# A change to a kernel

A Trainium2 kernel in raw Bass. Each change is traced through the code before it is run; then its result is given, and at the end why.

## The inputs

From the reference program:

~~~python
kernel_name = 'mk_perceiver_d2_seqx_r8_ce5e40'
~~~

The reference program's inputs, by name, type and shape:

~~~text
x: float32 [8, 64, 256]
ctx_2048: float32 [8, 128, 256]
L0_xattn_Wq: float32 [256, 256]
L0_xattn_bq: float32 [256]
L0_xattn_Wkv: float32 [256, 512]
L0_xattn_bkv: float32 [512]
L0_xattn_Wp: float32 [256, 256]
L0_xattn_bp: float32 [256]
L0_attn_Wq: float32 [256, 2048]
L0_attn_Wk: float32 [256, 2048]
L0_attn_Wv: float32 [256, 2048]
L0_attn_Wo: float32 [2048, 256]
L0_attn_lambda_init: float32 [16]
L0_ffn_w_gate: float32 [256, 8]
L0_ffn_w_gate_up: float32 [8, 256, 256]
L0_ffn_w_down: float32 [8, 128, 256]
L0_ffn_w_sh_gate_up: float32 [256, 1024]
L0_ffn_w_sh_down: float32 [512, 256]
L1_xattn_q_w: float32 [256, 2048]
L1_xattn_q_b: float32 [2048]
L1_xattn_k_w: float32 [256, 2048]
L1_xattn_k_b: float32 [2048]
L1_xattn_v_w: float32 [256, 2048]
L1_xattn_v_b: float32 [2048]
L1_xattn_ki_w: float32 [256, 2048]
L1_xattn_ki_b: float32 [2048]
L1_xattn_vi_w: float32 [256, 2048]
L1_xattn_vi_b: float32 [2048]
L1_xattn_o_w: float32 [2048, 256]
L1_xattn_o_b: float32 [256]
L1_xattn_nq_s: float32 [2048]
L1_xattn_nkt_s: float32 [2048]
L1_xattn_nki_s: float32 [2048]
L1_attn_W_latent: float32 [256, 128]
L1_attn_b_latent: float32 [128]
L1_attn_W_d: float32 [256, 2048]
L1_attn_b_d: float32 [2048]
L1_attn_W_proj: float32 [2048, 256]
L1_attn_b_proj: float32 [256]
L1_ffn_Wg: float32 [8, 256]
L1_ffn_w1: float32 [8, 704, 256]
L1_ffn_w3: float32 [8, 704, 256]
L1_ffn_w2: float32 [8, 256, 704]
~~~

## The kernel

This version passes the check below. Parts that the changes do not touch are left out, as marked.

~~~python
from contextlib import ExitStack
import numpy as np
import concourse.bass as bass
from concourse import mybir
ALU = mybir.AluOpType
ACT = mybir.ActivationFunctionType
AX = mybir.AxisListType
F32 = mybir.dt.float32
F32R = mybir.dt.float32r
BF16 = mybir.dt.bfloat16
I16 = mybir.dt.int16
I32 = mybir.dt.int32
U32 = mybir.dt.uint32
P = 128
D = 256
C2 = D // P
B, T = 8, 64
NT = B * T // P
NTOK = B * T
S = 128
NKT = B
H = 16
HD0 = 16
HW = 64
HD = 128
E0, E1 = 8, 8
# ... lines 27 to 32 stand in the diff
PLACED = TILES - 2
ROUND = 12582912.0
LN255 = float(np.log(255.0))
RING = 4
# ... lines 37 to 48 left out
NROW = R_LAM + H
# ... lines 50 to 54 left out
    def up(self):
        self.n += 1
        return self.base + self.n
def build(nc, x_in, ctx_in, w_x0, w_l0a, w_l0f, w_l1p, w_l1x, w_l1a, w_l1f, gates, vecs, rows, ident_in, mask_in, rope_in, rotm_in, wl_in, out):
    with ExitStack() as top:
        def sem(name):
            return top.enter_context(nc.semaphore(name))
        def sb(name, shape, dt=F32, ctx=top):
            return ctx.enter_context(nc.sbuf_tensor(name, shape, dt))
        ps = top.enter_context(nc.psum_tensor("ps", [P, 8, 512], F32))
# ... lines 65 to 79 left out
        row = sb("row", [1, NROW])
# ... lines 81 to 83 left out
        gate = sb("gate", [P, 2, C2, 8])
# ... lines 85 to 88 left out
        xgt = sb("xgt", [P, 2, C2, P], ctx=mw)
        act_g = sb("act_g", [P, 2, WIDE], ctx=mw)
        hx = sb("hx", [P, WIDE], ctx=mw)
        hx_hi = sb("hx_hi", [P, 2, WIDE], F32R, mw)
        hx_lo = sb("hx_lo", [P, 2, WIDE], F32R, mw)
# ... lines 94 to 101 left out
        ctx = sb("ctx", [P, NKT, D])
        below = sb("below", [P, P], BF16)
        ones_bf = sb("ones_bf", [P, P], BF16)
        before = sb("before", [P, NT, 8], BF16)
# ... lines 106 to 112 stand in the diff
        mx = sb("mx", [P, 8])
        sm = sb("sm", [P, 8])
        rc = sb("rc", [P, 8])
# ... lines 116 to 140 left out
        x0 = {n: sem("x0_" + n) for n in (
            "wx_hi", "filled", "mm", "ke", "ve", "dve", "q2", "vr", "vq", "qrep", "kint", "kd", "k1", "kres", "k2", "krep", "idbf", "vti", "vi_t", "vi", "pta",
            "turn", "qkt", "s", "nm", "nb", "e", "pt", "pv", "rs", "out", "y", "at_t", "at_hi", "at_lo")}
        turned_in = [sem("x0_turned_in_%d" % r) for r in range(RING)]
        wv_loaded, wv_hi, wv_lo = sem("wv_loaded"), sem("wv_hi"), sem("wv_lo")
        l0 = {n: sem("l0_" + n) for n in ("lam", "q", "v", "qe", "ke", "ve", "s", "se", "dve", "sh", "e", "d", "t", "te", "pv", "ohi", "olo")}
        ff = {n: sem("ff_" + n) for n in ("lg", "dve", "shift", "e", "comb", "gates", "g", "sg", "h", "hhi", "hlo", "ev")}
        l1 = {n: sem("l1_" + n) for n in ("set", "sqq", "kst", "qst", "sqk", "acck", "accq", "accp", "ms", "var", "placed", "s", "se", "dve", "sh", "e", "p", "t", "te", "u", "uhi", "ulo", "ohi", "olo")}
        la = {n: sem("la_" + n) for n in ("wl", "tab", "kd", "km", "lt", "lte", "dve", "q", "qm", "qe", "s", "sh", "e", "p", "t", "te", "pv", "ohi", "olo")}
        again = {
# ... lines 151 to 160 stand in the diff
        def mo_at(name, n):
            return again[name][1] + n
# ... lines 163 to 187 left out
        def load_block(sp, n, k, m, src, stage, skip=0, first=False):
# ... lines 189 to 199 left out
        def load_first(sp, src, stage, skip=0):
            for u in range(2):
                load_block(sp, stage[0] + u, u, u, src, stage, skip, stage is L1A)
        def load_rest(sp, src, stage):
            first, count = stage[0], stage[1]
# ... lines 205 to 287 left out
        def half(k):
# ... lines 289 to 306 left out
        def ln_views(j, base=0):
            def of(buf):
# ... lines 309 to 351 left out
        def y_tile(t, o, w, first=False, final=False):
# ... lines 353 to 356 left out
        def y_add(o, w, first=False, final=False):
# ... lines 358 to 367 left out
        def flat(ap):
            return ap.rearrange("p a b -> p (a b)")
# ... lines 370 to 379 left out
        pt = sb("pt", [P, RING, B * S], BF16, m0)
# ... lines 381 to 390 left out
        vi = sb("vi", [P, NKT, D], BF16, m0)
        qkt = sb("qkt", [P, 2, NTOK + B * S], BF16, m0)
        ei = flat(kres[:]).bitcast(I16).rearrange("p (r n) -> p r n", r=RING)
        vf = acc[:].rearrange("p (c n) -> p c n", c=C2)
        nm = sb("nm", [P, 3], ctx=m0)
        nb = sb("nb", [P, 3], ctx=m0)
# ... lines 397 to 420 left out
        h_hi = sb("h_hi", [P, 2, 512], F32R, m2)
        h_lo = sb("h_lo", [P, 2, 512], F32R, m2)
# ... lines 423 to 428 left out
        sq = flat(soft[:])
        rk = flat(xn[:, 2:4, :]).rearrange("p (g k) -> p g k", g=4)
# ... lines 431 to 440 left out
        wk_lo = sb("wk_lo", [P, C2, 2, 2, T], F32R, m4)
        dtl = sb("dtl", [P, NT, P], ctx=m4)
# ... lines 443 to 450 stand in the diff
        og_hi = sb("og_hi", [P, 2, D], F32R, m5)
        og_lo = sb("og_lo", [P, 2, D], F32R, m5)
# ... lines 453 to 461 left out
        own_i = sb("own_i", [P, 2 * NT], I32, m5)
        own_tile = sb("own_tile", [P, 2 * NT], I32, m5)
        own_row = sb("own_row", [P, 2 * NT], I32, m5)
        in_tile = sb("in_tile", [P, 2 * NT, SLOTS], ctx=m5)
        token_v = sb("token_v", [P, 2 * NT, SLOTS], F32R, m5)
        tile_at = sb("tile_at", [P, SLOTS], ctx=m5)
        begun = sb("begun", [P, SLOTS, 8], ctx=m5)
        begun_sum = sb("begun_sum", [P, SLOTS], ctx=m5)
        expert_of = sb("expert_of", [P, SLOTS], I32, m5)
        gather_idx = sb("gather_idx", [P, SLOTS], U32, m5)
        scatter_idx = sb("scatter_idx", [P, SLOTS], U32, m5)
        unused = sb("unused", [P, SLOTS], ctx=m5)
# ... lines 474 to 477 left out
        weight_v = sb("weight_v", [P, 2 * NT, 2 * SLOTS], F32R, m5)
        slot_w = sb("slot_w", [P, SLOTS], ctx=m5)
# ... lines 480 to 486 stand in the diff
        sums_d = nc.dram_tensor("sums_d", (NTOK + P, D), F32)
        mu = ExitStack()
# ... lines 489 to 492 left out
        def setup_sync(sp):
            sp.dma_start(row[:], rows).then_inc(row_loaded, 16)
# ... lines 495 to 511 left out
        def setup_pool(pool):
# ... lines 513 to 518 left out
            nc.gpsimd.tensor_tensor(row_lo, row[:, 0:2 * D], row_hi.bitcast(F32), ALU.subtract).then_inc(row_lo_done, 1)
# ... lines 520 to 525 left out
        row_hi, row_lo, row_one = wa_hi[0:1, 0, 0:2 * D], wa_lo[0:1, 0, 0:2 * D], wa_hi[0:1, 1, 0:P]
# ... lines 527 to 531 left out
        def l0x_pe_before(pe):
# ... lines 533 to 584 left out
            for c in range(C2):
                pe.wait_ge(x0["ke"], c + 1)
# ... lines 587 to 597 left out
        def l0x_turn_values(pe, c):
            pe.wait_ge(x0["vti"], 2 * (c + 1))
            pe.wait_ge(x0["qkt"], (3, 6)[c])
            for k in range(NKT):
                last = nc.tensor.transpose(bank_bf(1)[:, k * P:(k + 1) * P], vti[:, c, k * P:(k + 1) * P], ident_bf[:])
            last.then_inc(x0["vi_t"], 1)
# ... lines 604 to 606 left out
        def l0x_turn(pe, pair, part):
            if pair and part:
                pe.wait_ge(x0["qkt"], 2 * pair + part)
            if pair == 1:
                pe.wait_ge(x0["qkt"], 2)
            if (pair, part) in ((1, 1), (3, 0)):
                pe.wait_ge(x0["vi"], pair // 2 + 1)
# ... lines 614 to 617 left out
            last.then_inc(x0["turn"], 1)
        ACT_CASTS = (61, 63)
        UNITS, CAST, VL, TURN, OUT = NT * H, 4, 7, (2, 4), 6
        def slot(m):
# ... lines 622 to 624 left out
        def l0x_pe_unit(pe, n):
            k, a, t, pair, u = n % 8, (n % 8) // 4, n % 4, n // 8, (n // 8) % 2
            if n < UNITS:
                if k == 0 and n:
                    pe.wait_ge(x0["qkt"], 2 * pair + 2)
# ... lines 630 to 633 left out
                for j in range(2):
                    if n == 0:
                        pe.wait_ge(x0["qkt"], j + 1)
# ... lines 637 to 639 left out
            if n >= VL:
# ... lines 641 to 643 left out
                if kp == 0 and q % 4 == 0:
                    pe.wait_ge(x0["vi"], q // 4 + 1)
                if n - VL in ACT_CASTS:
                    pe.wait_ge(x0["pta"], ACT_CASTS.index(n - VL) + 1)
                else:
                    pe.wait_ge(x0["pt"], n - VL + 1 - sum(m < n - VL for m in ACT_CASTS))
# ... lines 650 to 659 left out
        def l0x_out(pe, c, tiles):
            pe.wait_ge(x0["at_lo"], c + 1)
# ... lines 662 to 665 left out
        def l0x_pe(pe):
            l0x_pe_before(pe)
            for n in range(UNITS + VL):
# ... lines 669 to 671 left out
                if n == UNITS:
                    pe.wait_ge(x0["qkt"], H)
                    pe.wait_ge(x0["out"], H // 4)
                    l0x_turn_out(pe, 0)
                if n == UNITS + 1:
                    pe.wait_ge(consts, CONSTS)
                    pe.wait_ge(x0["e"], UNITS - 1)
                    nc.tensor.matmul(ps[:, 4, 0:H], ones[0:1, :], row[:, R_LAM:R_LAM + H], start=True, stop=True).then_inc(l0["lam"], 1)
# ... lines 680 to 696 left out
        def l0x_pool_units(pool):
            def unit(n):
# ... lines 699 to 702 left out
                nc.gpsimd.tensor_copy(pt[:, r, :], pti[:, r, :]).then_inc(x0["pt"], 1)
            def bias(n):
                col, b = 2 * (n // 8) + (n % 4) * H + n % 8 // 4, n % 3
                pool.wait_ge(x0["nm"], n + 1)
                if n >= 3:
                    pool.wait_ge(x0["e"], n - 2)
                nc.gpsimd.tensor_scalar(nb[:, b:b + 1], nm[:, b:b + 1], qs[:, col:col + 1], LN255, ALU.mult, ALU.add).then_inc(x0["nb"], 1)
# ... lines 710 to 712 left out
            for n in range(UNITS + CAST):
# ... lines 714 to 719 left out
                if n == 5:
                    pool.wait_ge(row_hi_done, 4)
                    nc.gpsimd.tensor_tensor(out_lo, row[:, R_BP:R_BP + D], out_hi.bitcast(F32), ALU.subtract).then_inc(row_lo_done, 1)
# ... lines 723 to 726 left out
        def l0x_sync(sp):
            for n in range(UNITS):
                r = n % RING
                sp.wait_ge(x0["e"], n + 1)
                if n >= RING:
                    sp.wait_ge(x0["pt"], n - RING + 1)
                sp.dma_start_transpose(pti[:, r, :].rearrange("p (k q) -> p k q", q=P), ei[:, r, :]).then_inc(turned_in[r], 16)
        def l0x_act(act):
# ... lines 735 to 737 left out
            nc.scalar.activation(row_hi, row[:, 0:2 * D], ACT.Copy).then_inc(row_hi_done, 1)
# ... lines 739 to 753 left out
            nc.scalar.activation(out_hi, row[:, R_BP:R_BP + D], ACT.Copy).then_inc(row_hi_done, 1)
            act.wait_ge(consts, CONSTS)
            act.wait_ge(set_up, SET_UP)
            def rounded(j):
                act.wait_ge(x0["ke"], j + 1)
                nc.scalar.activation(kf[:, 4 * j:4 * j + 4, :], kf[:, 4 * j:4 * j + 4, :], ACT.Identity, bias=rnd[:, 0:1]).then_inc(x0["kint"], 1)
            def values(c):
                act.wait_ge(x0["mm"], 4 + c)
                nc.scalar.activation(vf[:, c, :], flat(ps[:, V_BANK[c]:V_BANK[c] + 2, :]), ACT.Identity, bias=vec[:, XVB + c:XVB + c + 1]).then_inc(x0["ve"], 1)
# ... lines 763 to 776 left out
            for part in range(2):
                cols = slice(PART * P * part, min(PART * P * (part + 1), NTOK + B * S))
                act.wait_ge(x0["turn"], part + 1)
                nc.scalar.activation(qkt[:, 0, cols], turn_bank(0, part)[:, 0:cols.stop - cols.start], ACT.Copy).then_inc(x0["qkt"], 1)
            values(1)
            act.wait_ge(x0["vr"], 1)
            nc.scalar.activation(vf[:, 0, :], vf[:, 0, :], ACT.Identity, bias=rnd[:, 0:1], scale=vr[:, 0:1]).then_inc(x0["vq"], 1)
            def unit(n):
                k, pair, u = n % 8, n // 8, (n // 8) % 2
                act.wait_ge(x0["nb"], n + 1)
# ... lines 787 to 791 left out
                nc.scalar.activation(ei[:, n % RING, :], slot(n), ACT.Exp, bias=nb[:, n % 3:n % 3 + 1],
                                     scale=qs[:, col:col + 1], accum_out=sums[:, u, k:k + 1]).then_inc(x0["e"], 1)
            for n in range(UNITS):
                unit(n)
            for c in range(C2):
                act.wait_ge(x0["at_t"], c + 1)
                nc.scalar.activation(xt_hi[:, c, :], ps[:, 1 + c, :], ACT.Copy, scale=vs[:, c:c + 1]).then_inc(x0["at_hi"], 1)
                if c == 0:
                    act.wait_ge(l0["lam"], 1)
                    nc.scalar.activation(lam[:], ps[:, 4, 0:H], ACT.Exp, scale=-1.0).then_inc(l0["lam"], 1)
                    for m in ACT_CASTS:
                        act.wait_ge(turned_in[m % RING], (m // RING + 1) * 16)
                        act.wait_ge(x0["pv"], m - RING + 1)
                        nc.scalar.activation(pt[:, m % RING, :], pti[:, m % RING, :], ACT.Copy).then_inc(x0["pta"], 1)
                    hi_part(act, "a", 0, L0A[0], L0A)
                    value_hi(act, 0)
        def l0x_dve(dve):
# ... lines 809 to 847 left out
            def key_scaled(j):
                nc.vector.tensor_tensor(heads(kf, j), in_bank(K_BANK[j]), per_head(kr, j), ALU.mult).then_inc(x0["ke"], 1)
# ... lines 850 to 883 left out
            def turned(pair, part):
                cols = slice(PART * P * part, min(PART * P * (part + 1), NTOK + B * S))
                dve.wait_ge(x0["turn"], 2 * pair + part + 1)
                nc.vector.tensor_copy(qkt[:, pair % 2, cols], turn_bank(pair, part)[:, 0:cols.stop - cols.start]).then_inc(x0["qkt"], 1)
# ... lines 888 to 895 left out
            def unit(n):
                k, pair, u = n % 8, n // 8, (n // 8) % 2
                if n < UNITS:
                    dve.wait_ge(x0["s"], n + 1)
                    if n >= 3:
                        dve.wait_ge(x0["nb"], n - 2)
                    nc.vector.tensor_reduce(nm[:, n % 3:n % 3 + 1], slot(n), AX.X, ALU.max, negate=True).then_inc(x0["nm"], 1)
# ... lines 903 to 906 left out
            def low(c):
                dve.wait_ge(x0["at_hi"], c + 1)
                nc.vector.scalar_tensor_tensor(xt_lo[:, c, :], ps[:, 1 + c, :], vs[:, c:c + 1], xt_hi[:, c, :].bitcast(F32), ALU.mult, ALU.subtract).then_inc(x0["at_lo"], 1)
            value_max(0)
            value_scale(0)
            for n in range(UNITS + OUT + 1):
# ... lines 913 to 915 left out
                if n in VI_TURN:
                    k = VI_TURN.index(n)
                    dve.wait_ge(x0["vi_t"], k + 1)
                    nc.vector.tensor_copy(vi[:, :, k * P:(k + 1) * P], bank_bf(1).rearrange("p (k d) -> p k d", d=P)).then_inc(x0["vi"], 1)
# ... lines 920 to 981 left out
        def l0a_scores(pe, h, u):
            pe.wait_ge(l0["qe"], h + 1)
            pe.wait_ge(l0["ke"], h + 1)
# ... lines 985 to 991 left out
        def l0a_out(pe, h, u, first=False, final=False):
# ... lines 993 to 1091 left out
        def l0a_dve(dve):
# ... lines 1093 to 1106 left out
            def head(h, u):
# ... lines 1108 to 1127 left out
                nc.vector.tensor_scalar(rc[:, 4:8], rc[:, 4:8], lam[:, bass.ds(h, 1)], None, ALU.mult).then_inc(l0["dve"], 1)
# ... lines 1129 to 1194 left out
        def ffn_down(m, u, bank, r0, r1, first, final, closing=False):
# ... lines 1196 to 1202 left out
        def ffn_act(act, m, u):
# ... lines 1204 to 1206 left out
            nc.scalar.activation(sg[:, u, :], ps[:, 2 * u, :], ACT.Silu).then_inc(ff["sg"], 1)
        def ffn_act_hi(act, m, u, nb_used):
# ... lines 1209 to 1211 left out
            nc.scalar.activation(h_hi[:, u, :], hh[:, u, :], ACT.Copy).then_inc(ff["hhi"], 1)
        def ffn_dve(dve, n, m, u, routed=None):
# ... lines 1214 to 1221 left out
            nc.vector.tensor_tensor(h_lo[:, u, :], hh[:, u, :], h_hi[:, u, :].bitcast(F32), ALU.subtract).then_inc(ff["hlo"], 1)
# ... lines 1223 to 1260 left out
        def l0f_act(act):
# ... lines 1262 to 1264 left out
            def chunk(i, u):
# ... lines 1266 to 1277 left out
        def l0f_dve(dve):
            ln_dve(dve, 2, 4)
            nc.vector.memset(comb[:, 8:12, :], 1.0)
            def chunk(m, u):
# ... lines 1282 to 1356 left out
        def key_store(dve, m):
            bank = 2 + 2 * (m % 2)
            dve.wait_ge(used_of(m), block_of(m) + 1)
            nc.vector.tensor_scalar(row_of(kst, m), flat(ps[:, bank:bank + 2, :]), vec[:, KB + m:KB + m + 1], None, ALU.add).then_inc(l1["kst"], 1)
# ... lines 1361 to 1516 left out
        def l1x_act(act):
# ... lines 1518 to 1542 left out
            def outs(h, u):
# ... lines 1544 to 1546 left out
                nc.scalar.activation(ot_hi[:, u, 0, :], ps[:, VALUE_BANK[u], :], ACT.Identity, bias=vec[:, bass.ds(h + VB, 1)]).then_inc(l1["ohi"], 1)
# ... lines 1548 to 1577 left out
        def l1x_dve(dve):
# ... lines 1579 to 1590 left out
            def dispatch_tables():
                dve.wait_ge(mo["count"], mo_at("count", 4))
                nc.vector.tensor_copy(per_p[:, 0:1], idx_p[:, 0:1]).then_inc(mo["table"], 1)
                dve.wait_ge(mo["table"], mo_at("table", 1))
                nc.vector.tensor_scalar(idx_p[:, 1:2], idx_p[:, 0:1], 3, None, ALU.bitwise_and).then_inc(mo["table"], 1)
                dve.wait_ge(mo["table"], mo_at("table", 2))
                nc.vector.tensor_scalar(per_p[:, 1:2], idx_p[:, 1:2], float(P), 0.5, ALU.mult, ALU.add).then_inc(mo["table"], 1)
                nc.vector.tensor_scalar(per_p[:, 3:4], idx_p[:, 1:2], 0.0, None, ALU.is_equal).then_inc(mo["table"], 1)
# ... lines 1599 to 1606 stand in the diff
                if m == MS_AT + 2:
                    dispatch_tables()
                if m < H - 1:
# ... lines 1610 to 1612 left out
                if m == MS_AT + 1:
                    variance(slice(0, NKT), ps[:, 2, 0:NKT], 1)
# ... lines 1615 to 1618 left out
                if m == ONES_AT + 2:
                    dve.wait_ge(l1["ms"], 3)
                    for p in range(2):
                        r = slice(T * p, T * (p + 1))
                        last = nc.vector.tensor_copy(rk[r].rearrange("p (G e) k -> p G e k", e=2), ps[r, 4:6, :].rearrange("p G (q e k) -> p q G e k", q=2, e=2)[:, p])
                    last.then_inc(l1["placed"], 1)
            dve.wait_ge(l1["placed"], 1)
# ... lines 1626 to 1649 left out
            def outs(h, u):
                dve.wait_ge(l1["ohi"], h + 1)
                nc.vector.scalar_tensor_tensor(ot_lo[:, u, 0, :], ps[:, VALUE_BANK[u], :], vec[:, bass.ds(h + VB, 1)], ot_hi[:, u, 0, :].bitcast(F32), ALU.add, ALU.subtract).then_inc(l1["olo"], 1)
# ... lines 1653 to 1683 left out
            nc.vector.tensor_tensor(rk, rk, rms[:, NKT:NKT + NT].unsqueeze(2).broadcast_to([P, NT, S]), ALU.mult).then_inc(l1["placed"], 1)
            dve.wait_ge(l1["placed"], 2)
# ... lines 1686 to 1718 left out
        def l1a_scores(pe, j):
            pe.wait_ge(la["qe"], j + 1)
# ... lines 1721 to 1811 left out
        def l1a_act(act):
# ... lines 1813 to 1817 left out
            def table(k, n):
# ... lines 1819 to 1832 left out
            def turned(j):
                act.wait_ge(la["t"], j + 1)
                nc.scalar.activation(flat(dtl[:]), ps[:, 2, :], ACT.Copy).then_inc(la["te"], 1)
# ... lines 1836 to 1864 left out
        def l1a_dve(dve):
# ... lines 1866 to 1868 left out
            def keys():
# ... lines 1870 to 1874 left out
                nc.vector.tensor_tensor(flat(krot[:]), flat(krot[:]), flat(kodd[:]), ALU.add).then_inc(la["km"], 1)
# ... lines 1876 to 1878 left out
            def rotated(j):
                dve.wait_ge(la["qm"], 2 * j + 2)
                nc.vector.tensor_tensor(flat(qrot[:]), flat(qrot[:]), flat(qodd[:]), ALU.add).then_inc(la["qe"], 1)
# ... lines 1882 to 1918 left out
            outs(STEPS - 1, 1)
            close_y(dve, 4, (b_used, NA + H // 2))
# ... lines 1921 to 1930 stand in the diff
            for k in range(2):
                sp.wait_ge(ln_xn, 2 * 5 + k + 1)
                sp.dma_start(xn_d[k * 2 * P:(k + 1) * 2 * P].rearrange("(t p) d -> p t d", p=P), xn[:, 2 * k:2 * k + 2, :]).then_inc(xn_stored, 16)
            sp.wait_ge(mo["expert"], mo_at("expert", 1))
            for m in range(1, TILES):
                r = m % RAWS
                e = sp.value_load(expert_of[0:1, m:m + 1], min_val=0, max_val=E1 - 1)
                if m >= RAWS:
                    sp.wait_ge(mo["up"], mo_at("up", m - RAWS + 1))
# ... lines 1940 to 1947 stand in the diff
                sp.wait_ge(mo["total"], mo_at("total", k + 1))
                sp.dma_start(out[:, 2 * k:2 * k + 2, :], x[:, 2 * k:2 * k + 2, :]).then_inc(stored, 16)
            sp.wait_ge(stored, 32)
# ... lines 1951 to 1957 stand in the diff
                pe.wait_ge(ln_hi, 2 * 5 + k + 1)
                for t in half(k):
                    for c in range(C2):
                        last = nc.tensor.matmul(ps[:, 6, 8 * t:8 * t + 8], xt_full[:, c, t * P:(t + 1) * P], gate[:, 1, c, :], start=c == 0, stop=c == 1)
# ... lines 1962 to 1968 stand in the diff
                nc.tensor.matmul(ranks[:, t:NT, :], ones_bf[:], chosen[:, 0:NT - t, :], start=False, stop=False, skip_group_check=True)
            pe.wait_ge(mo["chosen"], mo_at("chosen", 2))
# ... lines 1971 to 1977 left out
            pe.wait_ge(mo["first_at"], mo_at("first_at", 1))
            for c in range(C2):
                for t in range(NT):
                    last = nc.tensor.matmul(ps[:, 4, c * P:(c + 1) * P], xn[:, t, c * P:(c + 1) * P], first_at[:, t, :], start=t == 0, stop=t == NT - 1)
            last.then_inc(mo["x_t"], 1)
            pe.wait_ge(mo["token_v"], mo_at("token_v", 1))
            for k in range(2):
                pe.wait_ge(mo["place"], mo_at("place", k + 1))
                for j in range(4 * k, 4 * k + 4):
                    last = nc.tensor.matmul(ps[:, 6, 0:SLOTS], place_j[:, j, :], token_v[:, j, :], start=j == 0, stop=j == 7)
            last.then_inc(mo["tokens"], 1)
            def slot_weights():
                pe.wait_ge(mo["weight_v"], mo_at("weight_v", 1))
                for j in range(8):
                    last = nc.tensor.matmul(ps[:, 7, 0:2 * SLOTS], place_j[:, j, :], weight_v[:, j, :], start=j == 0, stop=j == 7)
# ... lines 1993 to 1998 left out
                    last = nc.tensor.transpose(ps[:, 6, c * P:(c + 1) * P], xg[:, r, c * P:(c + 1) * P], ident[:])
                last.then_inc(mo["x_t"], 1)
# ... lines 2001 to 2015 stand in the diff
                pe.wait_ge(mo["dw_lo"], mo_at("dw_lo", m + 1))
                pe.wait_ge(mo["h_lo"], mo_at("h_lo", m + 1))
                if m:
                    pe.wait_ge(mo["scaled"], mo_at("scaled", m))
                for k in range(CHUNKS):
                    cols = slice(k * P, (k + 1) * P)
                    last = mm3(ps[:, 7, 0:D], (hx_hi[:, u, cols], hx_lo[:, u, cols]), (dw_hi[:, u, k, :], dw_lo[:, u, k, :]), k == 0, k == CHUNKS - 1)
                last.then_inc(mo["down"], 1)
            busy(pe, 2, 1)
            for m in range(TILES + 1):
                if m < TILES:
# ... lines 2027 to 2029 left out
                if m + 1 < TILES:
                    gathered(m + 1)
                if m and m < TILES:
                    down(m - 1)
            down_last(pe)
# ... lines 2035 to 2041 stand in the diff
            last.then_inc(mo["down"], 1)
        def rows_placed(pe, m):
            i = m - PLACED
            if i == 0:
                pe.wait_ge(mo["last_at"], mo_at("last_at", 2 * NT))
            pe.wait_ge(mo["scaled"], mo_at("scaled", m + 1))
            for t in range(NT):
                nc.tensor.matmul(last_rows(t // 2)[:, t % 2, :], last_at[:, i, t, :], og_hi[:, i, :], start=i == 0 and t % 2 == 0, stop=False, skip_group_check=True)
                last = nc.tensor.matmul(last_rows(t // 2)[:, t % 2, :], last_at[:, i, t, :], og_lo[:, i, :], start=False, stop=i == 1 and t % 2 == 1, skip_group_check=True)
                if i == 1 and t % 2 == 1:
                    last.then_inc(mo["placed"], 1)
        def last_rows(k):
            return ps[:, up_banks(LAST - 1) + k, :].rearrange("p (t d) -> p t d", t=2)
        def l1f_pool(pool):
            def gather(m):
# ... lines 2057 to 2059 left out
                nc.gpsimd.indirect_dma_start(xg[:, r, :], None, xn_d[:, :], bass.IndirectOffsetOnAxis(gather_idx[:, m:m + 1], 0)).then_inc(gather_landed[r], 16)
            def scatter(m):
# ... lines 2062 to 2066 left out
                nc.gpsimd.indirect_dma_start(sums_d[:, :], bass.IndirectOffsetOnAxis(scatter_idx[:, m:m + 1], 0), og[:, m % 2, :], None, compute_op=ALU.add).then_inc(added, 16)
# ... lines 2068 to 2073 left out
            for m in range(PLACED + 2):
                if m >= 2:
                    scatter(m - 2)
                if m + 3 < TILES:
                    gather(m + 3)
        def l1f_act(act):
            def x_copy(m):
                act.wait_ge(mo["x_t"], mo_at("x_t", m + 1))
                if m >= 2:
                    act.wait_ge(mo["up"], mo_at("up", m - 1))
                nc.scalar.activation(flat(xgt[:, m % 2, :, :]), ps[:, 6 if m else 4, 0:D], ACT.Copy).then_inc(mo["x_copied"], 1)
            def gate_of(m):
# ... lines 2086 to 2101 stand in the diff
                    act.wait_ge(mo["down"], mo_at("down", m - 1))
# ... lines 2103 to 2109 stand in the diff
            load_table(act, ACT.Silu)
            down_high(0)
            for j in range(2):
                act.wait_ge(ln_t, 2 * 5 + j + 1)
                nc.scalar.activation(xt_full[:, :, 2 * j * P:2 * (j + 1) * P].rearrange("p c (t n) -> p t c n", n=P), ln_views(j, 4)[0], ACT.Copy).then_inc(ln_hi, 1)
# ... lines 2115 to 2121 stand in the diff
                    x_copy(m + 1)
                if m < LAST:
                    h_high(m)
                if m + 1 < LAST:
                    down_high(m + 1)
            for m in (PLACED, LAST):
                act.wait_ge(mo["down"], mo_at("down", m + 1))
                nc.scalar.activation(og_hi[:, m - PLACED, :], ps[:, 7 if m < LAST else 6, 0:D], ACT.Copy, scale=slot_w[:, m:m + 1]).then_inc(mo["row_hi"], 1)
        def l1f_dve(dve):
# ... lines 2131 to 2137 stand in the diff
            nc.vector.tensor_copy(logit[:, :, 0:8], ps[:, 6, 0:8 * NT].rearrange("p (t e) -> p t e", t=NT)).then_inc(step, 1)
            dve.wait_ge(step, c.up())
            for t in range(NT):
# ... lines 2141 to 2156 left out
            nc.vector.tensor_scalar(over[:], ps[0:32, 6, 0:P], per_p[0:32, 1:2], None, ALU.is_gt).then_inc(mo["over"], 1)
# ... lines 2158 to 2164 left out
            nc.vector.tensor_tensor(own[:, 0, :], own[:, 2, :], own[:, 1, :], ALU.subtract).then_inc(step, 1)
            dve.wait_ge(step, c.up())
            nc.vector.tensor_scalar(own_i[:], flat(own[:, 0:2, :]), -1.0, None, ALU.add).then_inc(step, 1)
# ... lines 2168 to 2174 stand in the diff
            dve.wait_ge(step, c.up())
            nc.vector.tensor_scalar(expert_of[:], begun_sum[:], -1.0, None, ALU.add).then_inc(mo["expert"], 1)
            nc.vector.tensor_scalar(own_tile[:], own_i[:], 7, None, ALU.arith_shift_right).then_inc(step, 1)
            nc.vector.tensor_scalar(own_row[:], own_i[:], P - 1, None, ALU.bitwise_and).then_inc(step, 1)
            c.up()
            dve.wait_ge(step, c.up())
            def places(k):
                cols = slice(4 * k, 4 * k + 4)
                nc.vector.tensor_tensor(place_j[:, cols, :], count_j[:].unsqueeze(1).broadcast_to([P, 4, P]), own_row[:, cols].unsqueeze(2).broadcast_to([P, 4, P]), ALU.is_equal).then_inc(mo["place"], 1)
            places(0)
            nc.vector.tensor_tensor(in_tile[:], count_j[:, 0:SLOTS].unsqueeze(1).broadcast_to([P, 8, SLOTS]), own_tile[:].unsqueeze(2).broadcast_to([P, 8, SLOTS]), ALU.is_equal).then_inc(step, 1)
            dve.wait_ge(step, c.up())
            nc.vector.tensor_tensor(token_v[:], in_tile[:], token1[:].rearrange("p k t -> p (k t)").unsqueeze(2).broadcast_to([P, 8, SLOTS]), ALU.mult).then_inc(mo["token_v"], 1)
            places(1)
            dve.wait_ge(mo["tokens"], mo_at("tokens", 1))
            nc.vector.tensor_scalar(gather_idx[:], ps[:, 6, 0:SLOTS], -1.0, 0.0, ALU.add, ALU.max).then_inc(mo["gather_at"], 1)
            nc.vector.tensor_scalar(unused[:], ps[:, 6, 0:SLOTS], 0.0, per_p[:, 2:3], ALU.is_equal, ALU.mult).then_inc(step, 1)
            dve.wait_ge(step, c.up())
            nc.vector.scalar_tensor_tensor(scatter_idx[:], unused[:], -1.0, ps[:, 6, 0:SLOTS], ALU.add, ALU.add).then_inc(mo["scatter_at"], 1)
# ... lines 2194 to 2197 left out
            nc.vector.tensor_tensor(second[:], slot1[:], own[:, 1, :].unsqueeze(2).broadcast_to([P, NT, 8]), ALU.is_equal).then_inc(step, 1)
# ... lines 2199 to 2208 left out
            nc.vector.tensor_copy(own_w_hi[:], flat(own_w[:])).then_inc(step, 1)
            dve.wait_ge(step, c.up())
            nc.vector.tensor_tensor(own_w_lo[:], flat(own_w[:]), own_w_hi[:].bitcast(F32), ALU.subtract).then_inc(step, 1)
            dve.wait_ge(step, c.up())
            for part, cols in ((own_w_hi, slice(0, SLOTS)), (own_w_lo, slice(SLOTS, 2 * SLOTS))):
                last = nc.vector.tensor_tensor(weight_v[:, :, cols], in_tile[:], part[:].bitcast(F32).unsqueeze(2).broadcast_to([P, 8, SLOTS]), ALU.mult)
            last.then_inc(mo["weight_v"], 1)
            def product(m):
# ... lines 2217 to 2230 stand in the diff
                    dve.wait_ge(mo["row_hi"], mo_at("row_hi", m - PLACED + 1))
                    nc.vector.scalar_tensor_tensor(og_lo[:, m - PLACED, :], ps[:, 7 if m < LAST else 6, 0:D], slot_w[:, m:m + 1], og_hi[:, m - PLACED, :].bitcast(F32), ALU.mult, ALU.subtract).then_inc(mo["scaled"], 1)
# ... lines 2233 to 2236 left out
            def h_low(m):
                dve.wait_ge(mo["h_hi"], mo_at("h_hi", m + 1))
                nc.vector.tensor_tensor(hx_lo[:, m % 2, :], hx[:], hx_hi[:, m % 2, :].bitcast(F32), ALU.subtract).then_inc(mo["h_lo"], 1)
            def down_low(m):
# ... lines 2241 to 2251 stand in the diff
                dve.wait_ge(step, c.up())
                for i in range(2):
                    for t in range(NT):
                        nc.vector.tensor_scalar(last_at[:, i, t, :], count_j[:], float(t * P), last_id[:, i:i + 1], ALU.add, ALU.is_equal).then_inc(mo["last_at"], 1)
            def slot_weights():
                dve.wait_ge(mo["weights"], mo_at("weights", 1))
                nc.vector.tensor_copy(slot_w_lo[:], ps[:, 7, SLOTS:2 * SLOTS]).then_inc(step, 1)
                dve.wait_ge(step, c.up())
                nc.vector.tensor_tensor(slot_w[:], ps[:, 7, 0:SLOTS], slot_w_lo[:], ALU.add).then_inc(step, 1)
                dve.wait_ge(step, c.up())
            down_low(0)
            for m in range(TILES + 1):
                if m < TILES:
# ... lines 2265 to 2276 left out
            for k in range(2):
                dve.wait_ge(mo["placed"], mo_at("placed", k + 1))
                nc.vector.tensor_tensor(x[:, 2 * k:2 * k + 2, :], x[:, 2 * k:2 * k + 2, :], last_rows(k), ALU.add).then_inc(mo["total"], 1)
# ... lines 2280 to 2335 left out
def kernel(**inputs):
# ... lines 2337 to 2363 left out
    w_l1f = cat([turned_rows(g["L1_ffn_w1"]), turned_rows(g["L1_ffn_w3"]), g["L1_ffn_w2"].transpose(0, 2, 1).reshape(n1, P, D)], axis=2)
    gates = _np.stack([rows_to_partitions(g["L0_ffn_w_gate"]), rows_to_partitions(g["L1_ffn_Wg"].T)], axis=1)
    cols = [g[k].reshape(H, P).T for k in ("L1_xattn_q_b", "L1_xattn_ki_b", "L1_xattn_vi_b", "L1_xattn_nq_s", "L1_xattn_nki_s", "L1_attn_b_d")]
    vecs = cat(cols + [g["L1_attn_b_latent"].reshape(1, P).T, g["L0_xattn_bkv"][D:].reshape(C2, P).T], axis=1)
    two = [g["L0_xattn_bq"], g["L0_xattn_bkv"][:D], g["L0_xattn_bp"], g["L1_xattn_o_b"], g["L1_attn_b_proj"], g["L1_attn_b_latent"], g["L0_attn_lambda_init"]]
    rows = cat(two).reshape(1, NROW)
# ... lines 2370 to 2372 left out
    half = HD // 2
# ... lines 2374 to 2393 left out
~~~

## The check

Each version is built for the chip and then run in the instruction-level simulator with its race detector on. The run must end, and the outputs must be finite and agree with the reference within bounds. A version can fail by a data race, a semaphore race, a deadlock, NaN or inf, wrong values, a read of memory that it has not written, or a refusal by the build. The simulator fills memory that was never written with NaN and refuses most reads of bytes that still belong to an earlier tile.

## Change 1, to the kernel above

~~~diff
--- before.py
+++ after.py
@@ -27,6 +27,7 @@
 CH0 = 12
 CH1 = 11
 CHUNKS = 6
+FULL = CHUNKS - 1
 WIDE = CHUNKS * P
 TILES, SLOTS, RAWS, GATHERS = 15, 16, 4, 4
 LAST = TILES - 1
@@ -106,7 +107,7 @@
         count_j = sb("count_j", [P, P], I32)
         token1 = sb("token1", [P, 2, NT], I32)
         idx_p = sb("idx_p", [P, 2], I32)
-        per_p = sb("per_p", [P, 6])
+        per_p = sb("per_p", [P, 4])
         soft = sb("soft", [P, 3, 512])
         st, pr = soft[:, 0, :], soft[:, 1:3, :]
         rms = sb("rms", [P, NKT + NT])
@@ -151,10 +152,11 @@
             "logits": ("wx_hi", 3), "chosen": ("filled", 2), "counts": ("mm", 5), "over": ("ke", 2), "ranks": ("ve", 2), "token_v": ("dve", 13), "place": ("q2", 1),
             "tokens": ("vr", 2), "weight_v": ("vq", 2), "weights": ("qrep", 3), "dve": ("kint", 2), "shift": ("kd", 2), "tanh": ("k1", 2), "expert": ("kres", 2),
             "gather_at": ("k2", 2), "scatter_at": ("krep", 2), "x_t": ("idbf", 3), "x_copied": ("vti", 4),
-            "masks": ("turn", 16), "first_at": ("e", 64), "row_hi": ("pt", 62), "last_at": ("qkt", 16), "placed": ("at_lo", 2), "total": ("y", 1), "h_hi": ("vi", 2), "h_lo": ("vi_t", 2), "dw_hi": ("pta", 2), "dw_lo": ("out", 8), "up": ("s", 64), "gate": ("nm", 64), "h": ("nb", 64),
+            "first_at": ("e", 64), "row_hi": ("pt", 62), "last_at": ("qkt", 16), "placed": ("at_lo", 2), "total": ("y", 1), "h_hi": ("vi", 2), "h_lo": ("vi_t", 2), "dw_hi": ("pta", 2), "dw_lo": ("out", 8), "up": ("s", 64), "gate": ("nm", 64), "h": ("nb", 64),
             "down": ("pv", 64), "scaled": ("rs", 8), "count": ("at_t", 2), "table": ("at_hi", 2)}
         mo = {n: x0[first] for n, (first, _) in again.items()}
         tile_loaded, TURNED = turned_in, 16 * H * NT // RING
+        down_loaded, DOWN_AT = [l0[n] for n in ("q", "v", "qe", "ke")], H
         gather_landed = [sem("gather_landed_%d" % r) for r in range(GATHERS)]
         added = sem("added")
         sums_set, xn_stored, WV = wv_hi, wv_lo, H // VG
@@ -443,8 +445,6 @@
         m4.close()
         mc.close()
         m5 = ExitStack()
-        odd_of = sb("odd_of", [P, SLOTS], I32, m5)
-        masks = sb("masks", [P, 2, SLOTS], ctx=m5)
         first_at = sb("first_at", [P, NT, P], ctx=m5)
         last_id = sb("last_id", [P, 2], ctx=m5)
         last_at = sb("last_at", [P, 2, NT, P], F32R, m5)
@@ -480,7 +480,7 @@
         slot_w_lo = sb("slot_w_lo", [P, SLOTS], ctx=m5)
         dw_hi = sb("dw_hi", [P, 2, CHUNKS, D], F32R, m5)
         dw_lo = sb("dw_lo", [P, 2, CHUNKS, D], F32R, m5)
-        sb("spare_up", [P, 2304], ctx=m5)
+        sb("spare_up", [P, 2306 + 3 * SLOTS], ctx=m5)
         tw = sb("tw", [P, RAWS, CHUNKS, 6 * P], ctx=m5)
         m5.close()
         xn_d = nc.dram_tensor("xn_d", (NTOK, D), F32)
@@ -1599,8 +1599,6 @@
                 dve.wait_ge(mo["table"], mo_at("table", 4))
                 nc.vector.tensor_tensor(per_p[:, 1:2], per_p[:, 1:2], per_p[:, 3:4], ALU.subtract).then_inc(mo["table"], 1)
                 nc.vector.tensor_scalar(per_p[:, 2:3], per_p[:, 0:1], float(NTOK + 1), None, ALU.add).then_inc(mo["table"], 1)
-                nc.vector.tensor_scalar(per_p[:, 4:5], per_p[:, 0:1], float(P // 2), None, ALU.is_ge).then_inc(mo["table"], 1)
-                nc.vector.tensor_scalar(per_p[:, 5:6], per_p[:, 0:1], float(P // 2), None, ALU.is_lt).then_inc(mo["table"], 1)
                 nc.vector.tensor_scalar(below[:], count_j[:], per_p[:, 0:1], None, ALU.is_ge).then_inc(mo["table"], 1)
                 nc.vector.tensor_scalar(before[:], count_j[:, 0:32].rearrange("p (e k) -> p e k", k=4)[:, :, 0].unsqueeze(1).broadcast_to([P, NT, 8]), per_p[:, 0:1], float(P), ALU.is_gt, ALU.mult).then_inc(mo["table"], 1)
             for m in range(H):
@@ -1921,10 +1919,18 @@
         def slot_of_tile(m):
             return (m - 1) % RAWS
         def tiles_sync(sp):
-            def load_tile(r, slot, first):
-                sp.dma_start(tw[:, slot, :, :], w_l1f[bass.ds(first, CHUNKS)].rearrange("k p m -> p k m")).then_inc(tile_loaded[r], 16)
+            by_row = w_l1f.rearrange("k p m -> (k p) m")
+            def load_tile(r, slot, first, half, row):
+                chunks = w_l1f[bass.ds(first, FULL)].rearrange("k p m -> p k m")
+                sp.dma_start(tw[:, slot, 0:FULL, 0:4 * P], chunks[:, :, 0:4 * P]).then_inc(tile_loaded[r], 16)
+                for g in range(2):
+                    units = w_l1f[bass.ds(half, 1), :, 2 * P * g:2 * P * (g + 1)].rearrange("a p (c m) -> (a p) c m", c=C2)[:, :, bass.ds(row, P // 2)]
+                    sp.dma_start(tw[:, slot, FULL, 0:2 * P].rearrange("p (c g m) -> p g c m", c=C2, g=2)[:, g], units).then_inc(tile_loaded[r], 16)
+                sp.dma_start(tw[:, slot, 0:FULL, 4 * P:6 * P], chunks[:, :, 4 * P:6 * P]).then_inc(down_loaded[r], 16)
+                at = nc.s_assert_within(half * P + row, 0, 4 * CH1 * P - P, skip_runtime_bounds_check_because="the shared chunk's rows from its middle at most")
+                sp.dma_start(tw[:, slot, FULL, 4 * P:6 * P], by_row[bass.ds(at, P), 4 * P:6 * P]).then_inc(down_loaded[r], 16)
             sp.wait_ge(x_ready, 8)
-            load_tile(0, RAWS - 1, 0)
+            load_tile(0, RAWS - 1, 0, FULL, 0)
             sp.wait_ge(x_ready, 10)
             sp.dma_start(sums_d[0:NTOK].rearrange("(t p) d -> p t d", p=P), x[:]).then_inc(sums_set, 16)
             sp.dma_start(sums_d[NTOK:NTOK + P], x[:, 0, :]).then_inc(sums_set, 16)
@@ -1940,8 +1946,10 @@
                     sp.wait_ge(mo["dw_lo"], mo_at("dw_lo", m - RAWS + 1))
                 pair = e // 2
                 odd = nc.s_assert_within(e - 2 * pair, 0, 1, skip_runtime_bounds_check_because="the lowest bit of e")
-                first = nc.s_assert_within(pair * CH1 + odd * (CHUNKS - 1), 0, 4 * CH1 - CHUNKS, skip_runtime_bounds_check_because="four pairs of CH1 chunks")
-                load_tile(r, slot_of_tile(m), first)
+                first = nc.s_assert_within(pair * CH1 + odd * CHUNKS, 0, 4 * CH1 - FULL, skip_runtime_bounds_check_because="four pairs of CH1 chunks")
+                half = nc.s_assert_within(pair * CH1 + FULL, 0, 4 * CH1 - CHUNKS, skip_runtime_bounds_check_because="the chunk that a pair shares")
+                row = nc.s_assert_within(odd * (P // 2), 0, P // 2, skip_runtime_bounds_check_because="half a chunk")
+                load_tile(r, slot_of_tile(m), first, half, row)
             sp.wait_ge(added, 16 * PLACED)
             sp.dma_start(x[:], sums_d[0:NTOK].rearrange("(t p) d -> p t d", p=P)).then_inc(xn_stored, 16)
             for k in range(2):
@@ -1951,7 +1959,9 @@
         def up_banks(m):
             return 3 * (m % 2)
         def up_gate(m, g):
-            return flat(ps[:, up_banks(m):up_banks(m) + 3, :])[:, g * WIDE:(g + 1) * WIDE]
+            return flat(ps[:, up_banks(m):up_banks(m) + 3, :])[:, g * FULL * P:(g + 1) * FULL * P]
+        def up_half(m):
+            return flat(ps[:, up_banks(m):up_banks(m) + 3, :])[:, 2 * FULL * P:2 * FULL * P + P]
         def l1f_pe(pe):
             ln_pe(pe, 5, 4, idle=(2, 10, 2, 2))
             for k in range(2):
@@ -1962,7 +1972,7 @@
             last.then_inc(mo["logits"], 1)
             busy(pe, 2, 8)
             pe.wait_ge(mo["chosen"], mo_at("chosen", 1))
-            pe.wait_ge(mo["table"], mo_at("table", 10))
+            pe.wait_ge(mo["table"], mo_at("table", 8))
             ranks = ps[:, 7, 0:8 * NT].rearrange("p (t e) -> p t e", t=NT)
             nc.tensor.matmul(ranks, below[:], chosen[:], start=True, stop=False, skip_group_check=True)
             for t in range(1, NT):
@@ -2001,15 +2011,17 @@
             def up(m):
                 u, r = m % 2, m % RAWS
                 pe.wait_ge(mo["x_copied"], mo_at("x_copied", m + 1))
-                pe.wait_ge(tile_loaded[r], TURNED + 16 * (m // RAWS + 1))
+                pe.wait_ge(tile_loaded[r], TURNED + 48 * (m // RAWS + 1))
                 if m >= 2:
                     pe.wait_ge(mo["h"], mo_at("h", m - 1))
                 for g in range(2):
-                    for k in range(CHUNKS):
+                    for k in range(FULL):
                         for c in range(C2):
                             last = nc.tensor.matmul(up_gate(m, g)[:, k * P:(k + 1) * P], tw[:, slot_of_tile(m), k, (2 * g + c) * P:(2 * g + c + 1) * P], xgt[:, u, c, :], start=c == 0, stop=c == 1)
-                        if m == LAST and g == 1 and k == 1:
+                        if m == LAST and g == 1 and k == 2:
                             last.then_inc(mo["up"], 1)
+                for c in range(C2):
+                    last = nc.tensor.matmul(up_half(m), tw[:, slot_of_tile(m), FULL, c * P:(c + 1) * P], xgt[:, u, c, :], start=c == 0, stop=c == 1)
                 last.then_inc(mo["up"], 1)
             def down(m):
                 u = m % 2
@@ -2035,7 +2047,8 @@
             rows_placed(pe, PLACED)
             rows_placed(pe, LAST)
         def down_last(pe):
-            for i, k in enumerate((3, 4, 5, 0, 1, 2)):
+            pe.wait_ge(down_loaded[LAST % RAWS], DOWN_AT + 32 * (LAST // RAWS + 1))
+            for i, k in enumerate(range(CHUNKS)):
                 if i % 3 == 0:
                     pe.wait_ge(mo["h"], mo_at("h", TILES + i // 3))
                 last = nc.tensor.matmul(ps[:, 6, 0:D], hx[:, k * P:(k + 1) * P], tw[:, slot_of_tile(LAST), k, 4 * P:6 * P], start=i == 0, stop=i == CHUNKS - 1)
@@ -2086,16 +2099,15 @@
                 act.wait_ge(mo["up"], mo_at("up", m + 1))
                 if m >= 2:
                     act.wait_ge(mo["h"], mo_at("h", m - 1))
+                half = act_g[0:P // 2, m % 2, FULL * P:WIDE], up_half(m)[0:P // 2]
                 if m == LAST:
-                    nc.scalar.activation(act_g[:, m % 2, WIDE - P:WIDE], up_gate(m, 0)[:, WIDE - P:WIDE], ACT.Silu, scale=masks[:, 1, m:m + 1])
-                    nc.scalar.activation(act_g[:, m % 2, 3 * P:WIDE - P], up_gate(m, 0)[:, 3 * P:WIDE - P], ACT.Silu).then_inc(mo["gate"], 1)
-                    nc.scalar.activation(act_g[:, m % 2, P:3 * P], up_gate(m, 0)[:, P:3 * P], ACT.Silu)
-                    nc.scalar.activation(act_g[:, m % 2, 0:P], up_gate(m, 0)[:, 0:P], ACT.Silu, scale=masks[:, 0, m:m + 1]).then_inc(mo["gate"], 1)
+                    nc.scalar.activation(act_g[:, m % 2, 3 * P:FULL * P], up_gate(m, 0)[:, 3 * P:FULL * P], ACT.Silu)
+                    nc.scalar.activation(act_g[:, m % 2, 0:3 * P], up_gate(m, 0)[:, 0:3 * P], ACT.Silu).then_inc(mo["gate"], 1)
+                    act.wait_ge(mo["up"], mo_at("up", TILES + 1))
+                    nc.scalar.activation(*half, ACT.Silu).then_inc(mo["gate"], 1)
                     return
-                ends = slice(0, P), slice(WIDE - P, WIDE)
-                for k in range(2):
-                    nc.scalar.activation(act_g[:, m % 2, ends[k]], up_gate(m, 0)[:, ends[k]], ACT.Silu, scale=masks[:, k, m:m + 1])
-                nc.scalar.activation(act_g[:, m % 2, P:WIDE - P], up_gate(m, 0)[:, P:WIDE - P], ACT.Silu).then_inc(mo["gate"], 1)
+                nc.scalar.activation(act_g[:, m % 2, 0:FULL * P], up_gate(m, 0), ACT.Silu)
+                nc.scalar.activation(*half, ACT.Silu).then_inc(mo["gate"], 1)
             def h_high(m):
                 act.wait_ge(mo["h"], mo_at("h", m + 1))
                 if m >= 2:
@@ -2103,7 +2115,7 @@
                 nc.scalar.activation(hx_hi[:, m % 2, :], hx[:], ACT.Copy).then_inc(mo["h_hi"], 1)
             def down_high(m):
                 r, u = m % RAWS, m % 2
-                act.wait_ge(tile_loaded[r], TURNED + 16 * (m // RAWS + 1))
+                act.wait_ge(down_loaded[r], DOWN_AT + 32 * (m // RAWS + 1))
                 if m >= 2:
                     act.wait_ge(mo["down"], mo_at("down", m - 1))
                 nc.scalar.activation(dw_hi[:, u, :, :], tw[:, slot_of_tile(m), :, 4 * P:6 * P], ACT.Copy).then_inc(mo["dw_hi"], 1)
@@ -2115,7 +2127,6 @@
             act.wait_ge(mo["shift"], mo_at("shift", 1))
             nc.scalar.activation(shift[:], shift[:], ACT.Tanh).then_inc(mo["tanh"], 1)
             x_copy(0)
-            act.wait_ge(mo["masks"], mo_at("masks", 2))
             for m in range(TILES):
                 gate_of(m)
                 if m + 1 < TILES:
@@ -2131,7 +2142,7 @@
             c = Count(mo_at("dve", 0))
             step = mo["dve"]
             nc.vector.memset(logit[:, :, 8:16], SENT)
-            dve.wait_ge(mo["table"], mo_at("table", 10))
+            dve.wait_ge(mo["table"], mo_at("table", 8))
             nc.vector.tensor_scalar(tile_at[:], count_j[:, 0:SLOTS], float(P), None, ALU.mult).then_inc(mo["table"], 1)
             ln_dve_norm(dve, 5)
             dve.wait_ge(mo["logits"], mo_at("logits", 1))
@@ -2168,7 +2179,7 @@
             dve.wait_ge(step, c.up())
             nc.vector.tensor_tensor(first_at[:], count_j[:].unsqueeze(1).broadcast_to([P, NT, P]), own_i[:, 0:NT].unsqueeze(2).broadcast_to([P, NT, P]), ALU.is_equal).then_inc(mo["first_at"], 1)
             dve.wait_ge(mo["ranks"], mo_at("ranks", 2))
-            dve.wait_ge(mo["table"], mo_at("table", 11))
+            dve.wait_ge(mo["table"], mo_at("table", 9))
             nc.vector.tensor_tensor(begun[:], ps[:, 5, 0:8].unsqueeze(1).broadcast_to([P, SLOTS, 8]), tile_at[:].unsqueeze(2).broadcast_to([P, SLOTS, 8]), ALU.is_le).then_inc(step, 1)
             dve.wait_ge(step, c.up())
             nc.vector.tensor_reduce(begun_sum[:], begun[:], AX.X, ALU.add).then_inc(step, 1)
@@ -2217,14 +2228,17 @@
                 dve.wait_ge(mo["gate"], mo_at("gate", m + 1))
                 if m:
                     dve.wait_ge(mo["h_lo"], mo_at("h_lo", m))
+                half = hx[0:P // 2, FULL * P:WIDE], act_g[0:P // 2, m % 2, FULL * P:WIDE], up_half(m)[P // 2:P]
                 if m == LAST:
-                    dve.wait_ge(mo["up"], mo_at("up", TILES + 1))
-                    for k in range(2):
-                        cols = slice(3 * P * (1 - k), 3 * P * (2 - k))
-                        dve.wait_ge(mo["gate"], mo_at("gate", TILES + k))
-                        nc.vector.tensor_tensor(hx[:, cols], act_g[:, m % 2, cols], up_gate(m, 1)[:, cols], ALU.mult).then_inc(mo["h"], 1)
+                    cols = slice(0, 3 * P)
+                    nc.vector.tensor_tensor(hx[:, cols], act_g[:, m % 2, cols], up_gate(m, 1)[:, cols], ALU.mult).then_inc(mo["h"], 1)
+                    dve.wait_ge(mo["gate"], mo_at("gate", TILES + 1))
+                    cols = slice(3 * P, FULL * P)
+                    nc.vector.tensor_tensor(hx[:, cols], act_g[:, m % 2, cols], up_gate(m, 1)[:, cols], ALU.mult)
+                    nc.vector.tensor_tensor(*half, ALU.mult).then_inc(mo["h"], 1)
                     return
-                nc.vector.tensor_tensor(hx[:], act_g[:, m % 2, :], up_gate(m, 1), ALU.mult).then_inc(mo["h"], 1)
+                nc.vector.tensor_tensor(hx[:, 0:FULL * P], act_g[:, m % 2, 0:FULL * P], up_gate(m, 1), ALU.mult)
+                nc.vector.tensor_tensor(*half, ALU.mult).then_inc(mo["h"], 1)
             def scaled(m):
                 dve.wait_ge(mo["down"], mo_at("down", m + 1))
                 if m >= PLACED:
@@ -2241,11 +2255,7 @@
                 r, u = m % RAWS, m % 2
                 dve.wait_ge(mo["dw_hi"], mo_at("dw_hi", m + 1))
                 nc.vector.tensor_tensor(dw_lo[:, u, :, :], tw[:, slot_of_tile(m), :, 4 * P:6 * P], dw_hi[:, u, :, :].bitcast(F32), ALU.subtract).then_inc(mo["dw_lo"], 1)
-            dve.wait_ge(mo["expert"], mo_at("expert", 1))
-            nc.vector.tensor_scalar(odd_of[:], expert_of[:], 1, None, ALU.bitwise_and).then_inc(step, 1)
-            dve.wait_ge(step, c.up())
-            for k in range(2):
-                nc.vector.tensor_scalar(masks[:, k, :], odd_of[:], float(k), per_p[:, 4 + k:5 + k], ALU.is_equal, ALU.max).then_inc(mo["masks"], 1)
+            nc.vector.memset(hx[P // 2:P, FULL * P:WIDE], 0.0)
             def last_places():
                 dve.wait_ge(mo["scatter_at"], mo_at("scatter_at", 1))
                 nc.vector.tensor_copy(last_id[:], scatter_idx[:, PLACED:TILES]).then_inc(step, 1)
~~~

### Trace

1. Hunks in order.
- Constants: `FULL` = 5.
- `per_p` shrinks from 6 to 4 columns.
- The `masks` alias goes; `down_loaded` is four `l0` semaphores with base `DOWN_AT` = 16.
- `odd_of` and `masks` go; `spare_up` becomes 2306 + 48 = 2354 columns.
- Two `table` increments go.
- `load_tile` becomes five DMAs: three on `tile_loaded[r]`, two on `down_loaded[r]`; indices `first`, `half`, `row` change.
- `up_gate` is 640 wide; `up_half` is new; `table` waits drop to 8 and 9.
- `up`, `down_last`, `gate_of`, `down_high`, `product` follow the split.
- The mask block leaves the DVE stream; a memset of `hx[64:128, 640:768]` enters.

2. Does the `table` count agree? Increments now are `per_p[:,0:1]` 1, `idx_p` 2, `per_p[:,1:2]` 3, `per_p[:,3:4]` 4, subtract 5, `per_p[:,2:3]` 6, `below` 7, `before` 8. PE and DVE wait for 8. `tile_at` makes 9, and the wait before `begun` is 9. The removed columns 4 and 5 were read only by the removed mask lines among those printed. Closed.

3. The `step` count: the removed `odd_of` line carried one increment and one `c.up()`, so both go together. The `masks` wait on ACT goes with its two increments. The removed `expert` wait guarded only `odd_of`.

4. Weight indices. A pair owns 11 chunks; 704 rows per expert is 5.5 chunks. Even expert: `first` = 11·pair, chunks 0 to 4, and the shared chunk 5 with `row` 0. Odd: `first` = 11·pair + 6, chunks 6 to 10, with `row` 64. For e = 7: `first` = 39, its bound 44 − 5 = 39; `half` = 38, its bound 38; `at` = 38·128 + 64 = 4928, bound 5504. Tile 0 passes 0, 5, 0, which is expert 0. In bounds.

5. Half chunk layout. The source is [128, 2, 64] for each g. The destination, viewed as `"p (c g m) -> p g c m"`, puts (c, g, m) at 128c + 64g + m. `up_half` takes `c * P:(c + 1) * P` as the stationary operand, so output partitions 0–63 are gate units and 64–127 are up units. The two g DMAs fill all 256 columns, so nothing unwritten is read. Partition is dim 0 on the SBUF side.

6. Down rows. Chunk 5 of `tw` takes 128 rows from `at`. Rows 64–127 belong to the other expert or, for an odd one, to the next chunk. They are finite and all written. They contribute only if `hx[64:128, 640:768]` is non-zero; the memset makes that zero, and `product` writes only `hx[0:P // 2, FULL * P:WIDE]`. The zeros persist across tiles, as no printed later line writes them. Values agree.

7. Could the memset race with an earlier user of `hx` bytes, since it comes earlier than the first product did? By its place DVE has waited for `logits`, `tokens` and others from PE, issued after PE's earlier matmuls. The Trainium skill states that matmuls complete in program order, so PE's earlier reads are over. Some of the allocation lines of `mw` and those after them are left out, so other users are not visible. Afterwards ACT reads `hx[:]` behind `h`, and DVE's `h_low` behind `h_hi`, which follows `h`; DVE is FIFO, so the memset precedes.

8. PSUM columns. Gates 0:640, ups 640:1280, half 1280:1408 of the 1536 in three banks. Every matmul is 128 columns at a multiple of 128, so none crosses a bank. Each region runs c = 0 with start and c = 1 directly after it, so another region's cleared bits touch no open group.

9. LAST = 14 uses banks 0–2. The early increment comes at g = 1, k = 2: columns up to 640 + 384 = 1024, so banks 0 and 1 are complete and PE continues in bank 2 only. ACT then reads columns 0:640, banks 0 and 1. DVE, at `gate` 15, reads 640:1024, bank 1. Could ACT collide with DVE? After that increment ACT reads only `up_half`, bank 2, behind `up` 16. DVE enters bank 2 only at `gate` 16, after ACT's read. No conflict.

10. Counts at LAST. `up` 15 and 16; `gate` 15 on the `0:3 * P` activation, 16 on the half; `h` 15 after columns 0:384, 16 after the rest. `down_last` takes k = 0, 1, 2 behind 15 and 3, 4, 5 behind 16. ACT FIFO covers the uncounted `3 * P:FULL * P` activation. No cycle arises: `up(LAST)` does not wait for its own gate.

11. Middle tile, m = 5: ACT reads banks 3–5, increments `gate` to 6; DVE does two products and increments `h` to 6. PE `up(7)` waits `h` 6 before reusing banks 3–5. The product also waits `h_lo` 5, so `hx` is free.

12. Operand legality of the half product: output SBUF partition 0, in0 SBUF partition 0, in1 PSUM partition 64. The skill's VectorE page refuses differing starts among SBUF inputs; here only one input is in SBUF and one in PSUM, so neither the refusal nor the hang clause (two SBUF inputs) applies. The one-PSUM-input limit holds. Memset at partition 64 for 64 partitions stays within the array.

13. DMA counts. `tile_loaded`: base 256 (64 transposes over 4 semaphores, 16 each), three per tile, wait 256 + 48·(m//4 + 1). Tile 4's load is issued after `up` 1 and `dw_lo` 1, so tile 0's consumers have passed both waits and no later DMA can fill an earlier count. `down_loaded`: two per tile, 32. For LAST, r = 2, loads 2, 6, 10, 14: 16 + 128, which `down_last` waits for.

14. Is `DOWN_AT` = 16 right for all of `q`, `v`, `qe`, `ke`? The scores wait for `qe` and `ke` at h + 1 with 16 heads, which fits. The increments of `q` and `v` are left out; a grouped `v` would hang, but nothing printed shows that. The tile 0 load follows `x_ready` 8, apparently well after the layer-0 attention.

15. Space and address: removed 64 + 128 bytes and 8 of `per_p`; added 50·4 = 200. Net zero, so `tw` keeps its place if sizes are not rounded. Buffers of m5 before it move down by up to 200 bytes; whether `dw_hi` then touches a live older buffer depends on lines left out.

16. `s_assert_within` receives a plain 640 for tile 0; the printed lines do not show whether it takes an integer. This remains a small build risk.

17. No certain fault was found. The riskiest new access is the half chunk read by `down` through stale rows, closed by `nc.vector.memset(hx[P // 2:P, FULL * P:WIDE], 0.0)`. The remaining doubts are the unseen `q`/`v` totals, the moved m5 addresses and the integer assertion. The forecast is a pass.

Verdict before the run: it passes the check (chance of passing: 75 in 100).

### Result

The version passed the check. It also gave the right result on a Trainium2 chip.

## Why change 1 passed

A near version failed with a data race:

~~~text
RaceCondition: Single-core race (core 0)
READ(tw) without proper synchronization with prior op WRITE(tw) that updates l0_qe to 128, but this READ only waited on l0_qe >= 112. The prior op is SDMA packets on HWDGE queue of SP (qSPDynamicHW) engines 0,1,2,3,4,5,6,7,8,9,10,11,12,13,14,15 (#300 on engine 0).
Prior Instruction I-1386 :  SP DMACopy out=[dt.float32@tw_set+5120:[[18432, 128], [768, 5], [1, 256]], R64[SP_bcreg0_lo:SP_bcreg0_hi]] in=[dt.float32@w_l1f_set:R[SP_tmp_1384][[768, 128], [98304, 5], [1, 256]], R64[SP_bcreg0_lo:SP_bcreg0_hi]] queue=qSPDynamicHW mode=Copy oob_is_err=True cce_op=AluOpType.bypass single_packet=False ant_dge_precooked=True  update:S[l0_qe]+=16
[cut]
~~~

From that version to this one:

~~~diff
--- before.py
+++ after.py
@@ -2048,4 +2048,5 @@
             rows_placed(pe, LAST)
         def down_last(pe):
+            pe.wait_ge(down_loaded[LAST % RAWS], DOWN_AT + 32 * (LAST // RAWS + 1))
             for i, k in enumerate(range(CHUNKS)):
                 if i % 3 == 0:
~~~

The easiest place to break was `down_last`, which reads tile 14's down weights straight from `tw`. Before the change one DMA brought a whole tile on `tile_loaded[r]`, so the wait in `up(LAST)` also covered `down_last`. Now columns `4 * P:6 * P` arrive by two DMAs on `down_loaded[r]`, and `up` waits only for `tile_loaded[r]`. The other `down_loaded` wait is in `down_high`, which is called as `down_high(0)` and then as `down_high(m + 1)` under `if m + 1 < LAST`, so never for tile 14.

The line that holds it is `pe.wait_ge(down_loaded[LAST % RAWS], DOWN_AT + 32 * (LAST // RAWS + 1))`: semaphore index 2, `l0["qe"]`, at 16 + 128 = 144, after tiles 2, 6, 10 and 14.

The near version differs only by lacking that line. Its message fits: offset 5120 is slot 1 (4608) plus 512, tile 14's slot and down columns. That DMA brings `l0_qe` to 128; the half-chunk DMA makes 144. The 112 that had been waited for is 16 + 96, tile 10's threshold in `down_high`. The reader is cut from the message; it is likely the `down_last` matmul. The deciding rule, from the message and from the Trainium skill's DMA page, is that of a DMA's semaphore increment only the full count shows that its data has landed, and the read here was behind no wait for it.

The trace in hindsight. The forecast was right. Step 13 decided it: it computes 16 + 128 for r = 2 and finds `down_last` waiting for that. It does not say that tile 14 has no `down_high`, and step 17 names another access, the half chunk, as riskiest.

Step 9 is false in "After that increment ACT reads only `up_half`, bank 2": ACT later also reads banks 7 and 6 for `og_hi`. Its finding on banks 0 to 2 stands.

Steps 7, 14 and 15 rested partly on left-out lines. The pass settles for the checker the totals of `q` and `v`, the moved m5 addresses and the integer given to `s_assert_within`; the near message's 112 also agrees with base 16 for `qe`. The chip gave the right result in its run.

To carry over. When one load is split over two semaphores, list each reader of the second part and find its own wait, above all for a last iteration that skips the stage holding the usual wait.
